# A change to a kernel

A Trainium2 kernel in raw Bass. Each change is traced through the code before it is run; then its result is given, and at the end why.

## The inputs

The reference program's inputs, by name, type and shape:

~~~text
x: float32 [12500, 256]
src: int32 [200000]
dst: int32 [200000]
L0_gnn_W: float32 [256, 256]
L0_gnn_att_src: float32 [4, 64]
L0_gnn_att_dst: float32 [4, 64]
L0_gnn_bias: float32 [256]
L0_gnn_ln_gamma: float32 [256]
L0_gnn_ln_beta: float32 [256]
L0_mix_w_norm1: float32 [256]
L0_mix_w_qkv: float32 [256, 768]
L0_mix_w_out: float32 [256, 256]
L0_mix_b_out: float32 [256]
L0_mix_w_norm2: float32 [256]
L0_ffn_gamma: float32 [256]
L0_ffn_beta: float32 [256]
L0_ffn_Wr: float32 [256, 8]
L0_ffn_br: float32 [8]
L0_ffn_W1: float32 [8, 256, 512]
L0_ffn_b1: float32 [8, 512]
L0_ffn_W2: float32 [8, 512, 256]
L0_ffn_b2: float32 [8, 256]
~~~

## The kernel

This version passes the check below. Parts that the changes do not touch are left out, as marked.

~~~python
from contextlib import ExitStack, contextmanager
import concourse.bass as bass
from concourse import mybir
P = 128
N = 12500
D = 256
E = 200000
TILES = (N + P - 1) // P
TAIL = N - (TILES - 1) * P
NP = TILES * P
GH = 4
GF = D // GH
# ... lines 13 to 16 left out
ROW = D + 2 * GH
WIDE = D + 4 * GH
G = 4
SPAN = G * P
SUPERS = -(-E // SPAN)
RING = 6
TURN = RING * G
# ... lines 24 to 26 left out
PAIRS = SUPERS + WINDOWS - 1
# ... lines 28 to 30 left out
ENTRY = 4
# ... lines 32 to 37 left out
EPART = 125
# ... lines 39 to 42 left out
EXPERTS = 8
HID = 512
HC = HID // P
EX_RING = 4
# ... lines 47 to 53 stand in the diff
BF16 = mybir.dt.bfloat16
U32 = mybir.dt.uint32
# ... lines 56 to 61 left out
def allocate(nc, ctx):
    def sb(name, shape, dt=F32):
        return ctx.enter_context(nc.sbuf_tensor(name, shape, dt))
# ... lines 65 to 67 left out
    s.src_table = nc.dram_tensor("src_table", [P * COLS, 1], I32).ap()
    s.dst_row = nc.dram_tensor("dst_row", [P * COLS, 1], I16).ap()
    s.src_placed = nc.dram_tensor("src_placed", [P * COLS, 1], I32).ap()
# ... lines 71 to 78 stand in the diff
    s.scores = sb("scores", [P, TILES, 2 * GH])
    s.shift = sb("shift", [P, TILES, 2 * GH])
# ... lines 81 to 91 left out
def stage(nc):
    before = nc.snapshot_sems()
# ... lines 94 to 96 left out
def in_step(eng, steps, lag, count, head, ring):
# ... lines 98 to 111 left out
def from_item(eng, sem, n, first, value):
    if not isinstance(n, int) or n >= first:
        eng.wait_ge(sem, value)
def fixed(eng, value):
    return value if isinstance(value, int) else eng.snap(value)
# ... lines 117 to 126 left out
def project(nc, s, x, src_table, dst_row, dst, W, att_src, att_dst, w_norm1, w_qkv):
    with ExitStack() as ctx:
        def sb(name, shape, dt=F32):
            return ctx.enter_context(nc.sbuf_tensor(name, shape, dt))
        def psum(name, shape):
            return ctx.enter_context(nc.psum_tensor(name, shape, F32))
        def sem(name):
            return nc.alloc_semaphore(name=name)
# ... lines 135 to 142 left out
        tmp = sb("tmp", [P, TILES + 1])
# ... lines 144 to 173 left out
        consts = sem("a_consts")
# ... lines 175 to 421 left out
        def sb(name, shape, dt=F32):
            return ctx.enter_context(nc.sbuf_tensor(name, shape, dt))
# ... lines 424 to 435 left out
            def _(sp):
                rows = EPART - 1
                sp.dma_start(here[0:EPART, :], dst.rearrange("(p c) -> p c", p=EPART)).then_inc(dst_in, 16)
                sp.dma_start(behind[0:rows, :], dst[1:1 + rows * ECOL].rearrange("(p c) -> p c", p=rows)).then_inc(dst_in, 16)
                sp.dma_start(behind[rows:EPART, 0:ECOL - 1], dst[1 + rows * ECOL:E].rearrange("(p c) -> p c", p=1)).then_inc(dst_in, 16)
                sp.dma_start(behind[rows:EPART, ECOL - 1:ECOL], dst[E - 1:E].rearrange("(p c) -> p c", p=1)).then_inc(dst_in, 16)
            @block.gpsimd
            def _(g):
                g.wait_ge(signs_ready, 4)
                g.partition_all_reduce(signs_all[:, :], signs[:, :], P, RMAX).then_inc(reduced, 1)
# ... lines 446 to 469 left out
        def sb(name, shape, dt=F32):
            return ctx.enter_context(nc.sbuf_tensor(name, shape, dt))
        def sem(name):
            return nc.alloc_semaphore(name=name)
# ... lines 474 to 477 left out
        before = sb("j_before", [P, P])
        hot = sb("j_hot", [P, P])
        total = sb("j_total", [P, P])
        zeros = sb("j_zeros", [P, P])
# ... lines 482 to 486 left out
        part = sb("j_part", [P, 1])
# ... lines 488 to 499 left out
        counted = sem("j_counted")
# ... lines 501 to 506 left out
            def _(sp):
                with sp.If(faulty(sp, s, 0) != 0):
                    sp.dma_start(every_src[:, :], s.src_table.rearrange("(p c) o -> p (c o)", p=P)).then_inc(edges_in, 16)
                    sp.dma_start(every_dst[:, :], dst_table[:, :]).then_inc(edges_in, 16)
# ... lines 511 to 598 left out
def plan_pairs(nc, s, plan):
    with ExitStack() as ctx:
        def sb(name, shape, dt=F32):
            return ctx.enter_context(nc.sbuf_tensor(name, shape, dt))
        def sem(name):
            return nc.alloc_semaphore(name=name)
# ... lines 605 to 607 left out
        count = sb("count", [P, 512])
        after = sb("after", [P, PAIRS])
# ... lines 610 to 620 left out
        counted = sem("b_counted")
# ... lines 622 to 627 left out
            def _(g):
                g.iota(count[:, :], [[1, 512]], base=0, channel_multiplier=0,
                       allow_small_or_imprecise_dtypes=True).then_inc(counts_set, 1)
                g.wait_ge(peaked, 1)
                g.partition_all_reduce(peak_all[:, :], peak[:, :], P, RMAX).then_inc(reduced, 1)
            @block.tensor
            def _(pe):
                pe.wait_ge(masks, 2)
                pe.matmul(ps_window[:, 0:PAIRS], s.ones[0:WINDOWS, :], after[0:WINDOWS, :], start=True, stop=True)
                pe.matmul(ps_crossed[:, 0:SUPERS + 1], s.ones[0:WINDOWS, :], crossed[0:WINDOWS, :], start=True, stop=True).then_inc(counted, 1)
# ... lines 638 to 673 left out
def shift_by_target(nc, s, plan):
    with ExitStack() as ctx:
        def sb(name, shape, dt=F32):
            return ctx.enter_context(nc.sbuf_tensor(name, shape, dt))
        def sem(name):
            return nc.alloc_semaphore(name=name)
        index = sb("l_index", [P, G], I32)
        targets = sb("l_targets", [P, SPAN], I16)
        rows = sb("l_rows", [P, G, ROW])
# ... lines 683 to 696 left out
        with nc.Block() as block:
            @block.sync
            def _(sp):
                with sp.If(faulty(sp, s, 1) != 0):
                    table = s.src_table.rearrange("(p c) o -> p (c o)", p=P)
                    with sp.Fori(0, PAIRS) as n:
                        past = sp.value_load(plan.entry[0:1, bass.ds(n, 1), 2], min_val=1, max_val=SUPERS)
                        sp.wait_ge(folded, n + 1)
                        sp.dma_start(index[:, :], table[:, bass.ds(past * G - G, G)]).then_inc(edges_in, 16)
                        sp.dma_start(targets[:, :], s.dst_row[bass.ds(past * SPAN - SPAN, SPAN), :].rearrange("n o -> (n o)").partition_broadcast(P))\
                          .then_inc(edges_in, 16)
            @block.gpsimd
            def _(g):
                with g.If(faulty(g, s, 1) != 0):
                    with g.Fori(0, PAIRS) as n:
                        g.wait_ge(edges_in, n * 32 + 32)
                        g.sem_inc(s.wait_seen, 1)
                        for k in range(G):
                            g.indirect_dma_start(rows[:, k, :], None, s.node_rows,
                                                 bass.IndirectOffsetOnAxis(ap=index[:, k:k + 1], axis=0)).then_inc(rows_in, 16)
            @block.tensor
            def _(pe):
                with pe.If(faulty(pe, s, 1) != 0):
                    with pe.Fori(0, PAIRS) as n:
                        pe.wait_ge(wide_ready, n + 1)
                        for k in range(G):
                            for h in range(GH):
                                mm = pe.matmul(ps_wide[:, k, h * P:(h + 1) * P], wide[:, k, h, :], s.ident[:, :], start=True, stop=True)
                        mm.then_inc(turned, 1)
            @block.vector
            def _(v):
                with v.If(faulty(v, s, 1) != 0):
# ... lines 729 to 755 left out
                    v.tensor_tensor(peaks[:, :, :], peaks[:, :, :], s.scores[:, :, GH:2 * GH], ALU.add).then_inc(step, 1)
# ... lines 757 to 763 stand in the diff
        def sem(name):
            return nc.alloc_semaphore(name=name)
        index = sb("index", [P, 2, TURN], I32)
        targets = sb("targets", [P, RING, SPAN], I16)
        rows = sb("rows", [P, RING, G, ROW])
# ... lines 769 to 774 left out
        e2 = sb("e2", [P, 2, G, 2 * GH])
# ... lines 776 to 787 stand in the diff
        arrived = sem("c_arrived")
# ... lines 789 to 806 left out
        with nc.Block() as block:
            @block.sync
            def _(sp):
# ... lines 810 to 835 left out
                with sp.Fori(1, LOOPS) as i:
                    for m in range(UNROLL):
                        track(i * UNROLL + m, m, i * 2 + m // RING)
                for q in range(LOOPS * UNROLL, SUPERS):
# ... lines 840 to 846 stand in the diff
                    if j == 0:
                        g.wait_ge(index_in[b], two_turns * 16 + 16)
                        g.sem_inc(s.wait_seen, 1)
                    if not isinstance(q, int) or q >= RING:
                        g.wait_ge(slot_free, q - (RING - 1))
                        g.sem_inc(s.wait_seen, 1)
                    for k in range(G):
                        g.indirect_dma_start(rows[:, j, k, :], None, s.node_rows,
                                             bass.IndirectOffsetOnAxis(ap=index[:, b, j * G + k:j * G + k + 1], axis=0)).then_inc(rows_in[j], 16)
# ... lines 856 to 907 left out
                def weigh(n, j, turn):
                    here = slot(j)
                    v.wait_ge(w_ready, n + 1)
                    m = msg[:, j % MSGS, :, :]
                    v.tensor_tensor(m[:, :, 0:D].rearrange("p g (h f) -> p g h f", h=GH),
                                    rows[:, bass.ds(here, 1), :, 0:D].rearrange("p j g (h f) -> p (j g) h f", h=GH),
                                    m[:, :, D:SUM].unsqueeze(3).to_broadcast([P, G, GH, GF]), ALU.mult).then_inc(msg_ready, 1)
# ... lines 915 to 922 left out
            def _(act):
# ... lines 924 to 930 left out
                def weights(n, j, turn):
# ... lines 932 to 943 stand in the diff
                def turn_hot(n, j, turn):
                    pe.wait_ge(hotT_ready, n + 1)
                    from_item(pe, hot_ready, n, 2, n - 1)
# ... lines 947 to 969 left out
def combine(nc, s, x, gat_bias, w_out, b_out):
    with ExitStack() as ctx:
        def sb(name, shape, dt=F32):
            return ctx.enter_context(nc.sbuf_tensor(name, shape, dt))
        def psum(name):
            return ctx.enter_context(nc.psum_tensor(name, [P, 2, 512], F32))
        def sem(name):
            return nc.alloc_semaphore(name=name)
# ... lines 978 to 998 left out
        loaded = [sem(f"d_loaded{u}") for u in range(2)]
# ... lines 1000 to 1008 left out
        out_psum = sem("d_out_psum")
        hh_ready = sem("d_hh_ready")
        own_step = sem("d_own_step")
        tile_done = sem("d_tile_done")
        stored = [sem(f"d_stored{u}") for u in range(2)]
        hh_free = sem("d_hh_free")
        with nc.Block() as block:
# ... lines 1016 to 1021 left out
                def load(t, u, rows):
                    sp.wait_ge(tile_done, t + 1)
                    sp.dma_start(h_row[:, u, :], s.node_rows[bass.ds(t * P, P), :]).then_inc(loaded[u], 16)
                    sp.dma_start(q_in[:, u, :], s.queries[bass.ds(t * P, P), :]).then_inc(loaded[u], 16)
                    sp.dma_start(x_row[0:rows, u, :], x[bass.ds(t * P, rows), :]).then_inc(loaded[u], 16)
# ... lines 1027 to 1032 left out
            def _(g):
                g.sem_inc(hh_free, 2)
                g.wait_ge(w_in, 48)
                with g.Fori(0, TILES - 1, 2) as t0:
                    for u in range(2):
                        t = t0 + u
                        g.wait_ge(xn_ready, t + 1)
                        g.tensor_tensor(xn_bias[:, u, :], xn[:, u, :], bias_b[:, :], ALU.add).then_inc(xn_biased, 1)
                        g.tensor_tensor(xn_bout[:, u, :], xn[:, u, :], bout_b[:, :], ALU.add).then_inc(xn_biased, 1)
# ... lines 1042 to 1086 left out
            def _(v):
# ... lines 1088 to 1099 left out
                with v.Fori(0, TILES - 1, 2) as t0:
                    for u in range(2):
# ... lines 1102 to 1123 left out
                        v.wait_ge(own_step, base + 2)
                        v.tensor_tensor(split(own[:, 2, :]), split(own[:, 1, :]), per_head(rden), ALU.mult).then_inc(own_step, 1)
                        v.wait_ge(own_step, base + 3)
                        v.wait_ge(xn_biased, 2 * t + 2)
                        v.tensor_tensor(total, own[:, 2, :], xn_bias[:, u, :], ALU.add).then_inc(own_step, 1)
                        v.wait_ge(own_step, base + 4)
                        v.bn_stats(s.gat_stats[:, bass.ds(t, 1), :].rearrange("p t k -> p (t k)"), total).then_inc(s.gat_stat, 1)
                        v.wait_ge(out_psum, t + 1)
                        v.wait_ge(hh_free, t + 1)
                        v.tensor_tensor(hh[:, u, :], ps_o[:, u, 0:D], xn_bout[:, u, :], ALU.add).then_inc(hh_ready, 1)
                        v.wait_ge(hh_ready, t + 1)
# ... lines 1135 to 1141 stand in the diff
        def sem(name):
            return nc.alloc_semaphore(name=name)
# ... lines 1144 to 1147 left out
        tmp = sb("e_tmp", [P, TILES])
# ... lines 1149 to 1161 left out
        loaded = [sem(f"e_loaded{u}") for u in range(2)]
# ... lines 1163 to 1171 left out
        both_ready = sem("e_both_ready")
        g_step = sem("e_g_step")
# ... lines 1174 to 1179 stand in the diff
                sp.dma_start(gamma_b[:, :], gamma.partition_broadcast(P)).then_inc(w_in, 16)
                sp.dma_start(beta_b[:, :], beta.partition_broadcast(P)).then_inc(w_in, 16)
                sp.dma_start(w2_b[:, :], w_norm2.partition_broadcast(P)).then_inc(w_in, 16)
                sp.sem_inc(tile_done, 2)
                def load(t, u, rows):
# ... lines 1185 to 1195 stand in the diff
                with g.Fori(0, TILES - 1, 2) as t0:
                    for u in range(2):
                        t = t0 + u
                        g.wait_ge(hr_ready, t + 1)
                        g.tensor_tensor(hw[:, u, :], hr[:, u, :], w2_b[:, :], ALU.mult).then_inc(hw_ready, 1)
                        g.wait_ge(hw_ready, t + 1)
                        g.tensor_tensor(both[:, u, :], hw[:, u, :], hh[:, u, :], ALU.add).then_inc(both_ready, 1)
# ... lines 1203 to 1250 left out
def flat(table, t, *cols):
    part = table[(slice(None), bass.ds(t, 1)) + cols]
    return part.rearrange("p t d -> p (t d)") if len(part.shape) == 3 else part
def route(nc, s, gamma, beta, Wr, br):
    with ExitStack() as ctx:
        def sb(name, shape, dt=F32):
            return ctx.enter_context(nc.sbuf_tensor(name, shape, dt))
        def psum(name):
            return ctx.enter_context(nc.psum_tensor(name, [P, 2, 512], F32))
        def sem(name):
            return nc.alloc_semaphore(name=name)
# ... lines 1262 to 1265 left out
        tmp = sb("f_tmp", [P, TILES])
# ... lines 1267 to 1272 left out
        rows = sb("f_rows", [P, 2, D])
# ... lines 1274 to 1284 left out
        lowest = sb("lowest", [P, 2, TILES])
        gap = sb("gap", [P, TILES])
        odds = sb("odds", [P, TILES])
        slot_f = sb("slot_f", [P, 2, TILES])
        zeros = sb("f_zeros", [P, TILES])
        tiles_i = sb("tiles_i", [P, EXPERTS], I32)
        tiles_f = sb("tiles_f", [P, EXPERTS])
# ... lines 1292 to 1299 stand in the diff
        ps_tot = psum("f_ps_tot")
        w_in = sem("f_w_in")
        consts = sem("f_consts")
# ... lines 1303 to 1314 left out
        stored = [sem(f"f_stored{u}") for u in range(2)]
# ... lines 1316 to 1320 left out
        HALF = TILES // 2
        with nc.Block() as block:
            @block.sync
            def _(sp):
# ... lines 1325 to 1329 left out
                with sp.Fori(0, TILES - 1, 2) as t0:
                    for u in range(2):
                        t = t0 + u
                        sp.wait_ge(rows_ready, t + 1)
                        sp.dma_start(s.ffn_in[bass.ds(t * P, P), :], rows[:, u, :]).then_inc(stored[u], 16)
                        sp.wait_ge(stored[u], 8 * t0 + 16)
                        sp.sem_inc(row_free, 1)
            @block.gpsimd
            def _(g):
                g.iota(lane[:, :, :], [[0, TILES], [1, EXPERTS]], base=0, channel_multiplier=0,
                       allow_small_or_imprecise_dtypes=True).then_inc(consts, 1)
                g.iota(tile_id[:, :], [[1, EX_TILES]], base=0, channel_multiplier=0,
# ... lines 1342 to 1349 stand in the diff
            def _(act):
                act.wait_ge(root_in, 1)
                act.activation(root[:, :], tmp[:, :], ACT.Sqrt).then_inc(rooted, 1)
                act.wait_ge(root_in, 2)
                act.activation(root[:, :], tmp[:, :], ACT.Sqrt).then_inc(rooted, 1)
                act.wait_ge(scales, 2)
                def centre(t, u):
                    act.activation(centred[:, u, :], flat(s.sums, t, slice(0, D)), ACT.Identity,
                                   bias=b_in[:, bass.ds(t, 1)], scale=a_in[:, bass.ds(t, 1)]).then_inc(centred_ready, 1)
                def copy_rowsT(t, u):
# ... lines 1360 to 1372 left out
            def _(pe):
                pe.wait_ge(w_in, 64)
                with pe.Fori(0, TILES - 1, 2) as t0:
                    for u in range(2):
                        t = t0 + u
                        pe.wait_ge(rows_ready, t + 1)
                        for c in range(C):
                            mm = pe.transpose(ps_t[:, u, c * P:(c + 1) * P], rows[:, u, c * P:(c + 1) * P], s.ident[:, :])
                        mm.then_inc(rowsT_psum, 1)
                        pe.wait_ge(rowsT_ready, t + 1)
# ... lines 1383 to 1389 stand in the diff
                    pe.matmul(ps_rank[:, k, 0:HALF * EXPERTS], earlier[:, :], part, start=True, stop=True)
                    mm = pe.matmul(ps_tot[:, k, 0:HALF * EXPERTS], s.ones[:, :], part, start=True, stop=True)
                mm.then_inc(ranked, 1)
            @block.vector
            def _(v):
                v.tensor_scalar(tmp[:, :], s.state_var[:, :], 1e-5, None, ALU.add).then_inc(root_in, 1)
                v.wait_ge(rooted, 1)
                v.reciprocal(a_in[:, :], root[:, :]).then_inc(chain, 1)
                v.wait_ge(chain, 1)
                v.tensor_tensor(tmp[:, :], a_in[:, :], a_in[:, :], ALU.mult).then_inc(chain, 1)
# ... lines 1400 to 1410 left out
                with v.Fori(0, TILES - 1, 2) as t0:
                    for u in range(2):
# ... lines 1413 to 1415 left out
                        v.wait_ge(scaled_ready, t + 1)
                        v.wait_ge(row_free, t + 1)
# ... lines 1418 to 1424 stand in the diff
                    n[0] += 1
                    ins.then_inc(step, 1)
                    v.wait_ge(step, n[0])
# ... lines 1428 to 1439 left out
                v.tensor_tensor(gap[:, :], best[:, 1, :], best[:, 0, :], ALU.subtract).then_inc(gap_ready, 1)
                done(v.tensor_tensor(work[:, :, :], picked[0][:, :, :], picked[1][:, :, :], ALU.add))
# ... lines 1442 to 1449 stand in the diff
                    done(v.tensor_copy(totals[:, k * HALF:(k + 1) * HALF, :], ps_tot[:, k, 0:HALF * EXPERTS].rearrange(halves, e=EXPERTS)))
                for e in range(EXPERTS):
                    done(v.tensor_tensor_scan(running[:, :, e], totals[:, :, e], zeros[:, :], 0.0, ALU.add, ALU.add))
# ... lines 1453 to 1458 left out
                for k in range(2):
                    part = slice(k * HALF, (k + 1) * HALF)
                    done(v.tensor_tensor(work[:, part, :], place[:, part, :], ps_rank[:, k, 0:HALF * EXPERTS].rearrange(halves, e=EXPERTS), ALU.add))
                done(v.scalar_tensor_tensor(place[:, :, :], tile_start[:, :].unsqueeze(1).to_broadcast(TE), float(P), work[:, :, :], ALU.mult, ALU.add))
                for k in range(2):
                    done(v.tensor_tensor(work[:, :, :], picked[k][:, :, :], place[:, :, :], ALU.mult))
# ... lines 1465 to 1475 stand in the diff
        indexed = nc.alloc_semaphore(name="g_indexed")
        with nc.Block() as block:
            @block.sync
            def _(sp):
                def load(t, j, turn):
                    row = fixed(sp, t * P)
# ... lines 1482 to 1488 stand in the diff
                def scatter(t, j, turn, count=P):
# ... lines 1490 to 1496 stand in the diff
                                             rows[0:count, j, :], None).then_inc(scattered[j][k], 16)
                def scatter_or_tail(t, j, turn):
                    scatter(t, j, turn, TAIL if isinstance(t, int) and t == TILES - 1 else P)
                in_step(g, [scatter_or_tail], [0], TILES - 1, 5, 4)
                scatter_or_tail(TILES - 1, (TILES - 1) % 4, (TILES - 1) // 4)
# ... lines 1502 to 1508 stand in the diff
        def psum(name):
            return ctx.enter_context(nc.psum_tensor(name, [P, 2, 512], F32))
        def sem(name):
            return nc.alloc_semaphore(name=name)
# ... lines 1513 to 1537 stand in the diff
            return eng.value_load(s.expert_of[0:1, bass.ds(n, 1)], min_val=0, max_val=EXPERTS - 1)
        with nc.Block() as block:
            @block.sync
            def _(sp):
                for e in range(EXPERTS):
                    sp.dma_start(w1[:, e, :].rearrange("p (c n) -> p c n", c=C), W1[e].rearrange("(c p) n -> p c n", p=P)).then_inc(w_in, 16)
                    sp.dma_start(w2[:, e, :].rearrange("p (c n) -> p c n", c=HC), W2[e].rearrange("(c p) n -> p c n", p=P)).then_inc(w_in, 16)
# ... lines 1545 to 1562 stand in the diff
                def turn_rows(n, j, turn):
                    pe.wait_ge(loaded[j], turn * 16 + 16)
# ... lines 1565 to 1589 left out
            def _(act):
                act.wait_ge(w_in, WEIGHTS)
                def gelu(n, j, turn):
                    e = expert(act, n)
                    act.wait_ge(hT_psum, n + 1)
                    for c in range(HC):
                        ins = act.activation(actT[:, j % 2, c, :], ps_hT[:, j % 2, c * P:(c + 1) * P], ACT.Gelu,
                                             bias=b1T[:, bass.ds(e * HC + c, 1)])
# ... lines 1598 to 1600 left out
            def _(v):
                v.wait_ge(w_in, WEIGHTS)
# ... lines 1603 to 1671 stand in the diff
            gamma, beta, Wr, br, W1, b1, W2, b2, out):
    with ExitStack() as ctx:
        def sb(name, shape, dt=F32):
# ... lines 1675 to 1684 stand in the diff
        s.mix_stat = ctx.enter_context(nc.semaphore("mix_stat"))
        with stage(nc):
            project(nc, s, x, src_table, dst_row, dst, W, att_src, att_dst, w_norm1, w_qkv)
        with stage(nc), ExitStack() as plan_ctx:
            plan = Plan()
            plan.window = plan_ctx.enter_context(nc.sbuf_tensor("window", [1, PAIRS], I32))
            plan.entry = plan_ctx.enter_context(nc.sbuf_tensor("pair_entry", [1, PAIRS, ENTRY], I32))
            plan.pairs_before = plan_ctx.enter_context(nc.sbuf_tensor("pairs_before", [1, SUPERS + 1], I32))
            plan.node_id = plan_ctx.enter_context(nc.sbuf_tensor("pair_node_id", [P, PAIRS], F32))
            check_inputs(nc, s, dst)
# ... lines 1695 to 1715 stand in the diff
    from concourse import mybir as _mybir
    from concourse.bass_utils import run_bass_kernel_spmd as _run
    edges = {}
    for name, blank in (("src", 0), ("dst", NO_NODE)):
# ... lines 1720 to 1725 left out
    for name in _INS:
        a = _np.ascontiguousarray(inputs[name])
        arrays[f"in_{name}_dram"] = a
        args.append(nc.dram_tensor(f"in_{name}_dram", a.shape, _mybir.dt.from_np(a.dtype), kind="ExternalInput").ap())
    for i, (shape, dtype) in enumerate(_OUTS):
# ... lines 1731 to 1734 stand in the diff
~~~

## The check

Each version is built for the chip and then run in the instruction-level simulator with its race detector on. The run must end, and the outputs must be finite and agree with the reference within bounds. A version can fail by a data race, a semaphore race, a deadlock, NaN or inf, wrong values, a read of memory that it has not written, or a refusal by the build. The simulator fills memory that was never written with NaN and refuses most reads of bytes that still belong to an earlier tile.

## Change 1, to the kernel above

~~~diff
--- before.py
+++ after.py
@@ -47,7 +47,8 @@
 EX_HEAD = 4
 EX_TILES = (2 * N + EXPERTS * (P - 1)) // P
 EX_TILES = EX_HEAD + -(-(EX_TILES - EX_HEAD) // EX_RING) * EX_RING
-ZERO_TILES = 4
+BLANK_TILES = 4
+XW = D + 4
 F32 = mybir.dt.float32
 I32 = mybir.dt.int32
 I16 = mybir.dt.int16
@@ -71,8 +72,7 @@
     s.dst_placed = nc.dram_tensor("dst_placed", [P * COLS, 1], I16).ap()
     s.mixed = nc.dram_tensor("mixed", [NP, D], F32).ap()
     s.ffn_in = nc.dram_tensor("ffn_in", [NP, D], F32).ap()
-    s.expert_in = nc.dram_tensor("expert_in", [EX_TILES * P, D], F32).ap()
-    s.expert_out = nc.dram_tensor("expert_out", [EX_TILES * P, D], F32).ap()
+    s.expert_in = nc.dram_tensor("expert_in", [EX_TILES * P, XW], F32).ap()
     s.big = sb("big", [P, TILES * SUM])
     s.x_tiles = s.big[:, 0:(TILES + 1) * D].rearrange("p (t d) -> p t d", d=D)
     s.sums = s.big[:, :].rearrange("p (t d) -> p t d", d=SUM)
@@ -757,7 +757,7 @@
                     v.wait_ge(step, PAIRS * STEPS + 1)
                     v.scalar_tensor_tensor(s.shift[:, :, GH:2 * GH], peaks[:, :, :], 0.2, peaks[:, :, :],
                                            ALU.mult, ALU.max).then_inc(step, 1)
-def attend_edges(nc, s, plan):
+def attend_edges(nc, s, plan, out):
     with ExitStack() as ctx:
         def sb(name, shape, dt=F32):
             return ctx.enter_context(nc.sbuf_tensor(name, shape, dt))
@@ -776,12 +776,12 @@
         e3 = sb("e3", [P, 2, G, GH])
         e4 = sb("e4", [P, 2, G, GH])
         msg = sb("msg", [P, MSGS, G, SUM])
-        zeros = sb("c_zeros", [P, ZERO_TILES, D])
+        blank = sb("c_blank", [P, BLANK_TILES, XW])
         ps_hot = ctx.enter_context(nc.psum_tensor("ps_hot", [P, 2, 1024], BF16))
         ps_tgt = ctx.enter_context(nc.psum_tensor("ps_tgt", [P, 2, 512], F32))
         ps_sum = ctx.enter_context(nc.psum_tensor("ps_sum", [P, 2, 512], F32))
-        zeros_set = sem("c_zeros_set")
-        zeros_stored = sem("c_zeros_stored")
+        blank_set = sem("c_blank_set")
+        blank_stored = sem("c_blank_stored")
         index_in = [sem(f"c_index_in{b}") for b in range(2)]
         targets_in = [sem(f"c_targets_in{j}") for j in range(RING)]
         rows_in = [sem(f"c_rows_in{j}") for j in range(RING)]
@@ -840,7 +840,10 @@
                     track(q, q % UNROLL, q // RING, q + RING - KEEP < SUPERS, q // RING + 2 < TURNS)
             @block.gpsimd
             def _(g):
-                g.memset(zeros[:, :, :], 0.0).then_inc(zeros_set, 1)
+                g.memset(blank[:, :, :], 0.0).then_inc(blank_set, 1)
+                g.wait_ge(blank_set, 1)
+                g.iota(blank[:, :, D:D + 1].bitcast(I32).rearrange("p t o -> p (t o)"), [[0, BLANK_TILES]], base=N,
+                       channel_multiplier=1).then_inc(blank_set, 1)
                 def gather(q, m, two_turns):
                     j = m % RING
                     b = m // RING
@@ -932,12 +935,13 @@
                     act.wait_ge(e_bounded, n + 1)
                     from_item(act, sum_psum, n, MSGS, n - (MSGS - 1))
                     act.activation(msg[:, j % MSGS, :, D:SUM], e4[:, j % 2, :, :], ACT.Exp, scale=-1.0).then_inc(w_ready, 1)
-                act.wait_ge(zeros_set, 1)
-                for a in range(0, EX_TILES, ZERO_TILES):
-                    b = min(a + ZERO_TILES, EX_TILES)
-                    act.dma_start(s.expert_in[a * P:b * P, :].rearrange("(t p) d -> p t d", p=P), zeros[:, 0:b - a, :]).then_inc(zeros_stored, 16)
+                act.wait_ge(blank_set, 2)
+                for a in range(0, EX_TILES, BLANK_TILES):
+                    b = min(a + BLANK_TILES, EX_TILES)
+                    act.dma_start(s.expert_in[a * P:b * P, :].rearrange("(t p) d -> p t d", p=P), blank[:, 0:b - a, :]).then_inc(blank_stored, 16)
+                act.dma_start(out[N:N + P, :], blank[:, 0, 0:D]).then_inc(blank_stored, 16)
                 in_pairs(act, [bound, copy_hot, weights], [1, 0, 1])
-                act.wait_ge(zeros_stored, 16 * -(-EX_TILES // ZERO_TILES))
+                act.wait_ge(blank_stored, 16 * (-(-EX_TILES // BLANK_TILES) + 1))
             @block.tensor
             def _(pe):
                 pe.wait_ge(table_ready, 1 + PARTS)
@@ -1135,7 +1139,7 @@
                         v.bn_stats(s.mix_stats[:, bass.ds(t, 1), :].rearrange("p t k -> p (t k)"), hh[:, u, :]).then_inc(s.mix_stat, 1)
                         v.wait_ge(s.mix_stat, t + 1)
                         v.sem_inc(tile_done, 1)
-def join(nc, s, x, gamma, beta, w_norm2):
+def join(nc, s, x, gamma, beta, w_norm2, out):
     with ExitStack() as ctx:
         def sb(name, shape, dt=F32):
             return ctx.enter_context(nc.sbuf_tensor(name, shape, dt))
@@ -1174,6 +1178,7 @@
         tile_done = sem("e_tile_done")
         stat = sem("e_stat")
         stat_agg = sem("e_stat_agg")
+        stored = sem("e_stored")
         with nc.Block() as block:
             @block.sync
             def _(sp):
@@ -1185,11 +1190,22 @@
                     sp.wait_ge(tile_done, t + 1)
                     sp.dma_start(hh[:, u, :], s.mixed[bass.ds(t * P, P), :]).then_inc(loaded[u], 16)
                     sp.dma_start(x_row[0:rows, u, :], x[bass.ds(t * P, rows), :]).then_inc(loaded[u], 16)
-                with sp.Fori(0, TILES - 3, 2) as t0:
-                    load(t0, 0, P)
-                    load(t0 + 1, 1, P)
+                def store(t, rows):
+                    sp.dma_start(out[bass.ds(t * P, rows), :], s.sums[0:rows, bass.ds(t, 1), 0:D].rearrange("p t d -> p (t d)")).then_inc(stored, 16)
+                load(0, 0, P)
+                load(1, 1, P)
+                with sp.Fori(2, TILES - 3, 2) as t0:
+                    for u in range(2):
+                        load(t0 + u, u, P)
+                        store(t0 + (u - 2), P)
                 load(TILES - 2, 0, P)
+                store(TILES - 4, P)
                 load(TILES - 1, 1, TAIL)
+                store(TILES - 3, P)
+                for t in (TILES - 2, TILES - 1):
+                    sp.wait_ge(tile_done, t + 3)
+                    store(t, P if t < TILES - 1 else TAIL)
+                sp.wait_ge(stored, 16 * TILES)
             @block.gpsimd
             def _(g):
                 g.wait_ge(w_in, 48)
@@ -1292,8 +1308,9 @@
         tile_end = sb("tile_end", [P, EXPERTS])
         tile_start = sb("tile_start", [P, EXPERTS])
         earlier = sb("earlier", [P, P])
-        tile_id = sb("tile_id", [1, EX_TILES])
-        owner = sb("f_owner", [1, 2, EX_TILES])
+        tile_id = sb("tile_id", [P, EX_TILES])
+        owner = sb("f_owner", [P, 2, EX_TILES])
+        first_tile = sb("f_first_tile", [1, 2, EX_TILES])
         ps_t = psum("f_ps_t")
         ps_l = psum("f_ps_l")
         ps_rank = psum("f_ps_rank")
@@ -1342,8 +1359,10 @@
                        allow_small_or_imprecise_dtypes=True).then_inc(consts, 1)
                 g.memset(zeros[:, :], 0.0).then_inc(consts, 1)
                 g.memset(owner[:, 0, :], 0.0).then_inc(consts, 1)
+                g.memset(first_tile[:, 0, :], 1.0).then_inc(consts, 1)
+                g.iota(s.tag[:, :, 0:1].bitcast(I32).rearrange("p t o -> p (t o)"), [[P, TILES]], base=0, channel_multiplier=1).then_inc(consts, 1)
                 g.memset(earlier[:, :], 1.0).then_inc(consts, 1)
-                g.wait_ge(consts, 5)
+                g.wait_ge(consts, 7)
                 g.affine_select(out=earlier[:, :], in_=earlier[:, :], compare_op=ALU.is_gt, fill=0.0,
                                 base=0, pattern=[[1, P]], channel_multiplier=-1).then_inc(consts, 1)
             @block.scalar
@@ -1383,7 +1402,7 @@
                         for c in range(C):
                             mm = pe.matmul(ps_l[:, u, 0:EXPERTS], rowsT[:, u, c, :], wr[:, c, :], start=(c == 0), stop=(c == C - 1))
                         mm.then_inc(logit_psum, 1)
-                pe.wait_ge(consts, 6)
+                pe.wait_ge(consts, 8)
                 pe.wait_ge(taken_ready, 1)
                 for k in range(2):
                     part = taken[:, k * HALF:(k + 1) * HALF, :].rearrange("p t e -> p (t e)")
@@ -1418,7 +1437,7 @@
                         v.tensor_tensor(rows[:, u, :], scaled[:, u, :], beta_b[:, :], ALU.add).then_inc(rows_ready, 1)
                         v.wait_ge(logit_psum, t + 1)
                         v.tensor_tensor(flat(logits, t, slice(0, EXPERTS)), ps_l[:, u, 0:EXPERTS], br_b[:, :], ALU.add).then_inc(logit_ready, 1)
-                v.wait_ge(consts, 6)
+                v.wait_ge(consts, 8)
                 v.wait_ge(logit_ready, TILES)
                 n = [0]
                 def done(ins):
@@ -1442,8 +1461,10 @@
                 v.tensor_tensor(taken[:, :, :], work[:, :, :], over_experts(s.valid[:, :]), ALU.mult).then_inc(taken_ready, 1)
                 v.wait_ge(odds_ready, 1)
                 done(v.tensor_scalar(tmp[:, :], odds[:, :], 1.0, None, ALU.add))
-                done(v.reciprocal(s.weight[:, 0, :], tmp[:, :]))
-                done(v.tensor_tensor(s.weight[:, 1, :], odds[:, :], s.weight[:, 0, :], ALU.mult))
+                done(v.reciprocal(gap[:, :], tmp[:, :]))
+                done(v.tensor_copy(s.tag[:, :, 2], gap[:, :]))
+                done(v.tensor_tensor(s.tag[:, :, 3], odds[:, :], gap[:, :], ALU.mult))
+                done(v.tensor_scalar(s.tag[:, :, 1], lowest[:, 0, :], float(EXPERTS), None, ALU.add))
                 v.wait_ge(ranked, 1)
                 halves = "p (t e) -> p t e"
                 for k in range(2):
@@ -1465,11 +1486,18 @@
                     done(v.tensor_reduce(slot_f[:, k, :], work[:, :, :], AX.X, ALU.add))
                 done(v.tensor_copy(s.slot[:, :, :], slot_f[:, :, :]))
                 for e in range(EXPERTS):
-                    done(v.scalar_tensor_tensor(owner[:, 1 - e % 2, :], tile_id[:, :], tile_end[0:1, e:e + 1], owner[:, e % 2, :], ALU.is_ge, ALU.add))
-                done(v.tensor_scalar(s.expert_of[:, :], owner[:, EXPERTS % 2, :], float(EXPERTS - 1), None, ALU.min))
+                    done(v.scalar_tensor_tensor(owner[:, 1 - e % 2, :], tile_id[:, :], tile_end[:, e:e + 1], owner[:, e % 2, :], ALU.is_ge, ALU.add))
+                done(v.tensor_scalar(s.expert_f[:, :], owner[:, EXPERTS % 2, :], float(EXPERTS - 1), None, ALU.min))
+                done(v.tensor_copy(s.expert_of[0:1, :], s.expert_f[0:1, :]))
+                for e in range(EXPERTS):
+                    done(v.tensor_scalar(owner[0:1, 0, :], tile_id[0:1, :], tile_end[0:1, e:e + 1], tiles_f[0:1, e:e + 1], ALU.is_ge, ALU.mult))
+                    done(v.tensor_tensor(first_tile[:, 1 - e % 2, :], first_tile[:, e % 2, :], owner[0:1, 0, :], ALU.add))
+                done(v.tensor_scalar(owner[0:1, 0, :], tile_id[0:1, :], tile_end[0:1, EXPERTS - 1:EXPERTS], 0.0, ALU.subtract, ALU.max))
+                done(v.tensor_tensor(first_tile[:, EXPERTS % 2, :], first_tile[:, EXPERTS % 2, :], owner[0:1, 0, :], ALU.add))
+                done(v.tensor_scalar(s.adds_before[0:1, :], first_tile[:, EXPERTS % 2, :], float(EX_TILES), None, ALU.min))
 def scatter_rows(nc, s):
     with ExitStack() as ctx:
-        rows = ctx.enter_context(nc.sbuf_tensor("g_rows", [P, 4, D], F32))
+        rows = ctx.enter_context(nc.sbuf_tensor("g_rows", [P, 4, XW], F32))
         index = ctx.enter_context(nc.sbuf_tensor("g_index", [P, 4, 2], I32))
         loaded = [nc.alloc_semaphore(name=f"g_loaded{j}") for j in range(4)]
         scattered = [[nc.alloc_semaphore(name=f"g_scattered{j}_{k}") for k in range(2)] for j in range(4)]
@@ -1482,7 +1510,7 @@
                     times = fixed(sp, turn * 16)
                     for k in range(2):
                         from_item(sp, scattered[j][k], t, 4, times)
-                    sp.dma_start(rows[:, j, :], s.ffn_in[bass.ds(row, P), :]).then_inc(loaded[j], 16)
+                    sp.dma_start(rows[:, j, 0:D], s.ffn_in[bass.ds(row, P), :]).then_inc(loaded[j], 16)
                 in_step(sp, [load], [0], TILES, 6, 4)
             @block.gpsimd
             def _(g):
@@ -1490,7 +1518,8 @@
                     g.wait_ge(loaded[j], turn * 16 + 16)
                     g.sem_inc(s.wait_seen, 1)
                     g.tensor_copy(index[:, j, :], s.slot[:, :, bass.ds(t, 1)].rearrange("p k t -> p (k t)")).then_inc(indexed, 1)
-                    g.wait_ge(indexed, t + 1)
+                    g.tensor_copy(rows[:, j, D:XW], s.tag[:, bass.ds(t, 1), :].rearrange("p t k -> p (t k)")).then_inc(indexed, 1)
+                    g.wait_ge(indexed, t * 2 + 2)
                     g.sem_inc(s.wait_seen, 1)
                     for k in range(2):
                         g.indirect_dma_start(s.expert_in, bass.IndirectOffsetOnAxis(ap=index[0:count, j, k:k + 1], axis=0),
@@ -1502,7 +1531,7 @@
                 for j in range(4):
                     for k in range(2):
                         g.wait_ge(scattered[j][k], 16 * len(range(j, TILES, 4)))
-def run_experts(nc, s, W1, b1, W2, b2):
+def run_experts(nc, s, W1, b1, W2, b2, out):
     with ExitStack() as ctx:
         def sb(name, shape, dt=F32):
             return ctx.enter_context(nc.sbuf_tensor(name, shape, dt))
@@ -1513,25 +1542,37 @@
         w1 = sb("w1", [P, EXPERTS, C * HID])
         w2 = sb("w2", [P, EXPERTS, HC * D])
         b1T = sb("b1T", [P, EXPERTS * HC])
-        b2_b = sb("b2_b", [P, EXPERTS, D])
-        rows = sb("x_rows", [P, EX_RING, D])
+        b2_b = s.big[:, 0:EXPERTS * D].rearrange("p (e d) -> p e d", d=D)
+        bias = s.big[:, EXPERTS * D:(EXPERTS + EX_RING) * D].rearrange("p (j d) -> p j d", d=D)
+        outs = s.big[:, (EXPERTS + EX_RING) * D:(EXPERTS + 2 * EX_RING) * D].rearrange("p (j d) -> p j d", d=D)
+        rows = sb("x_rows", [P, EX_RING, XW])
         rowsT = sb("x_rowsT", [P, 2, C, P])
+        gap = sb("x_gap", [P, EX_RING])
+        part = sb("x_part", [P, EX_RING])
+        weight = sb("x_weight", [P, EX_RING])
+        second = sb("x_second", [P, EX_RING])
+        token = sb("x_token", [P, EX_RING], I32)
         w1_now = sb("x_w1_now", [P, 2, C * HID])
         actT = sb("x_actT", [P, 2, HC, P])
-        outs = sb("x_outs", [P, EX_RING, D])
         ps_t = psum("x_ps_t")
         ps_hT = psum("x_ps_hT")
         ps_out = psum("x_ps_out")
         w_in = sem("x_w_in")
         loaded = [sem(f"x_loaded{j}") for j in range(EX_RING)]
-        stored = [sem(f"x_stored{j}") for j in range(EX_RING)]
+        added = [sem(f"x_added{j}") for j in range(EX_RING)]
+        adds_done = sem("x_adds_done")
         rowsT_psum = sem("x_rowsT_psum")
         rowsT_ready = sem("x_rowsT_ready")
+        tags_read = sem("x_tags_read")
+        halfway = sem("x_halfway")
+        weighted = sem("x_weighted")
+        bias_ready = sem("x_bias_ready")
         w1_ready = sem("x_w1_ready")
         hT_psum = sem("x_hT_psum")
         act_ready = sem("x_act_ready")
         out_psum = sem("x_out_psum")
         out_ready = sem("x_out_ready")
+        TRACK = EX_HEAD
         def in_tiles(eng, steps, lag):
             in_step(eng, steps, lag, EX_TILES, EX_HEAD, EX_RING)
         def expert(eng, n):
@@ -1545,18 +1586,29 @@
                     for c in range(HC):
                         sp.dma_start(b1T[:, e * HC + c:e * HC + c + 1], b1[e, c * P:(c + 1) * P].rearrange("(p o) -> p o", o=1)).then_inc(w_in, 16)
                 sp.dma_start(b2_b[:, :, :].rearrange("p e d -> p (e d)"), b2.rearrange("e d -> (e d)").partition_broadcast(P)).then_inc(w_in, 16)
+                sp.sem_inc(adds_done, 1)
                 def load(n, j, turn):
                     row = fixed(sp, n * P)
                     from_item(sp, rowsT_psum, n, EX_RING, n - EX_RING + 1)
+                    from_item(sp, tags_read, n, EX_RING, n * 2 - 2 * EX_RING + 2)
                     sp.dma_start(rows[:, j, :], s.expert_in[bass.ds(row, P), :]).then_inc(loaded[j], 16)
-                def store(n, j, turn):
-                    row = fixed(sp, n * P)
-                    sp.wait_ge(out_ready, n + 1)
-                    sp.dma_start(s.expert_out[bass.ds(row, P), :], outs[:, j, :]).then_inc(stored[j], 16)
-                in_tiles(sp, [load, store], [0, EX_HEAD])
+                def track(n, j, turn):
+                    sp.wait_ge(added[j], turn * 16 + 16)
+                    sp.sem_inc(adds_done, 1)
+                in_tiles(sp, [load, track], [0, TRACK])
+            WEIGHTS = 16 * (EXPERTS * (2 + HC) + 1)
+            @block.gpsimd
+            def _(g):
+                def add_rows(n, j, turn):
+                    before = g.value_load(s.adds_before[0:1, bass.ds(n, 1)], min_val=1, max_val=EX_TILES)
+                    g.wait_ge(out_ready, n + 1)
+                    g.wait_ge(adds_done, before)
+                    g.sem_inc(s.wait_seen, 1)
+                    g.indirect_dma_start(out, bass.IndirectOffsetOnAxis(ap=token[:, j:j + 1], axis=0),
+                                         outs[:, j, :], None, compute_op=ALU.add).then_inc(added[j], 16)
+                in_tiles(g, [add_rows], [0])
                 for j in range(EX_RING):
-                    sp.wait_ge(stored[j], 16 * (EX_TILES // EX_RING))
-            WEIGHTS = 16 * (EXPERTS * (2 + HC) + 1)
+                    g.wait_ge(added[j], 16 * (EX_TILES // EX_RING))
             @block.tensor
             def _(pe):
                 pe.wait_ge(w_in, WEIGHTS)
@@ -1603,69 +1655,35 @@
                 def copy_rowsT(n, j, turn):
                     v.wait_ge(rowsT_psum, n + 1)
                     v.tensor_copy(rowsT[:, j % 2, :, :], ps_t[:, j % 2, 0:D].rearrange("p (c n) -> p c n", c=C)).then_inc(rowsT_ready, 1)
-                def add_bias(n, j, turn):
-                    e = expert(v, n)
-                    v.wait_ge(out_psum, n + 1)
-                    from_item(v, stored[j], n, EX_RING, turn * 16)
-                    v.tensor_tensor(outs[:, j, :], ps_out[:, j % 2, 0:D], flat(b2_b, e, slice(0, D)), ALU.add).then_inc(out_ready, 1)
                 def place_w1(n, j, turn):
                     e = expert(v, n)
                     from_item(v, hT_psum, n, 2, n - 1)
                     v.tensor_copy(w1_now[:, j % 2, :], w1[:, bass.ds(e, 1), :].rearrange("p e n -> p (e n)")).then_inc(w1_ready, 1)
-                in_tiles(v, [copy_rowsT, place_w1, add_bias], [0, 0, 3])
-def finish(nc, s, out):
-    with ExitStack() as ctx:
-        def sb(name, shape, dt=F32):
-            return ctx.enter_context(nc.sbuf_tensor(name, shape, dt))
-        def sem(name):
-            return nc.alloc_semaphore(name=name)
-        rows = sb("k_rows", [P, 4, 2 * D])
-        index = sb("k_index", [P, 4, 2], I32)
-        part = sb("k_part", [P, 2, D])
-        result = sb("k_result", [P, 4, D])
-        gathered = [sem(f"k_gathered{j}") for j in range(4)]
-        indexed = sem("k_indexed")
-        halfway = sem("k_halfway")
-        summed = sem("k_summed")
-        stored = [sem(f"k_stored{j}") for j in range(4)]
-        with nc.Block() as block:
-            @block.gpsimd
-            def _(g):
-                def gather(t, j, turn):
-                    count = TAIL if isinstance(t, int) and t == TILES - 1 else P
-                    from_item(g, summed, t, 4, t - 3)
-                    g.tensor_copy(index[:, j, :], s.slot[:, :, bass.ds(t, 1)].rearrange("p k t -> p (k t)")).then_inc(indexed, 1)
-                    g.wait_ge(indexed, t + 1)
-                    g.sem_inc(s.wait_seen, 1)
-                    for k in range(2):
-                        g.indirect_dma_start(rows[0:count, j, k * D:(k + 1) * D], None, s.expert_out,
-                                             bass.IndirectOffsetOnAxis(ap=index[0:count, j, k:k + 1], axis=0)).then_inc(gathered[j], 16)
-                in_step(g, [gather], [0], TILES - 1, 5, 4)
-                gather(TILES - 1, (TILES - 1) % 4, (TILES - 1) // 4)
-            @block.vector
-            def _(v):
-                def first(t, j, turn):
-                    from_item(v, summed, t, 2, t - 1)
-                    v.wait_ge(gathered[j], turn * 32 + 32)
-                    v.scalar_tensor_tensor(part[:, j % 2, :], rows[:, j, 0:D], s.weight[:, 0, bass.ds(t, 1)],
-                                           flat(s.sums, t, slice(0, D)), ALU.mult, ALU.add).then_inc(halfway, 1)
-                def second(t, j, turn):
-                    v.wait_ge(halfway, t + 1)
-                    from_item(v, stored[j], t, 4, turn * 16)
-                    v.scalar_tensor_tensor(result[:, j, :], rows[:, j, D:2 * D], s.weight[:, 1, bass.ds(t, 1)],
-                                           part[:, j % 2, :], ALU.mult, ALU.add).then_inc(summed, 1)
-                in_step(v, [second, first], [1, 0], TILES, 6, 4)
-            @block.sync
-            def _(sp):
-                def store(t, j, turn):
-                    count = TAIL if isinstance(t, int) and t == TILES - 1 else P
-                    row = fixed(sp, t * P)
-                    sp.wait_ge(summed, t + 1)
-                    sp.dma_start(out[bass.ds(row, count), :], result[0:count, j, :]).then_inc(stored[j], 16)
-                in_step(sp, [store], [0], TILES - 1, 5, 4)
-                store(TILES - 1, (TILES - 1) % 4, (TILES - 1) // 4)
-                for j in range(4):
-                    sp.wait_ge(stored[j], 16 * len(range(j, TILES, 4)))
+                def gates(n, j, turn):
+                    v.wait_ge(loaded[j], turn * 16 + 16)
+                    v.tensor_tensor(gap[:, j:j + 1], rows[:, j, D + 2:D + 3], rows[:, j, D + 3:D + 4], ALU.subtract).then_inc(halfway, 1)
+                    v.tensor_copy(second[:, j:j + 1], rows[:, j, D + 3:D + 4]).then_inc(tags_read, 1)
+                def choose(n, j, turn):
+                    v.wait_ge(halfway, n * 2 + 1)
+                    v.tensor_scalar(part[:, j:j + 1], rows[:, j, D + 1:D + 2], s.expert_f[:, bass.ds(n, 1)], gap[:, j:j + 1],
+                                    ALU.is_equal, ALU.mult).then_inc(halfway, 1)
+                def weigh(n, j, turn):
+                    v.wait_ge(halfway, n * 2 + 2)
+                    v.wait_ge(tags_read, n * 2 + 1)
+                    v.tensor_tensor(weight[:, j:j + 1], part[:, j:j + 1], second[:, j:j + 1], ALU.add).then_inc(weighted, 1)
+                    from_item(v, added[j], n, EX_RING, turn * 16)
+                    v.tensor_copy(token[:, j:j + 1], rows[:, j, D:D + 1].bitcast(I32)).then_inc(tags_read, 1)
+                def weigh_bias(n, j, turn):
+                    e = expert(v, n)
+                    v.wait_ge(weighted, n + 1)
+                    v.tensor_scalar(bias[:, j, :], flat(b2_b, e, slice(0, D)), weight[:, j:j + 1], None, ALU.mult).then_inc(bias_ready, 1)
+                def add_bias(n, j, turn):
+                    v.wait_ge(bias_ready, n + 1)
+                    v.wait_ge(out_psum, n + 1)
+                    from_item(v, added[j], n, EX_RING, turn * 16)
+                    v.scalar_tensor_tensor(outs[:, j, :], ps_out[:, j % 2, 0:D], weight[:, j:j + 1], bias[:, j, :],
+                                           ALU.mult, ALU.add).then_inc(out_ready, 1)
+                in_tiles(v, [gates, copy_rowsT, choose, place_w1, weigh, add_bias, weigh_bias], [0, 0, 0, 0, 0, 3, 2])
 class Plan:
     pass
 def program(nc, x, src_table, dst_row, dst_table, dst, W, att_src, att_dst, gat_bias, ln_gamma, ln_beta, w_norm1, w_qkv, w_out, b_out, w_norm2,
@@ -1675,10 +1693,12 @@
             return ctx.enter_context(nc.sbuf_tensor(name, shape, dt))
         s = allocate(nc, ctx)
         s.fault = sb("fault", [P, 2], I32)
+        s.tag = sb("tag", [P, TILES, XW - D])
+        s.expert_f = sb("expert_f", [P, EX_TILES])
+        s.adds_before = sb("adds_before", [1, EX_TILES], I32)
         s.state_mean = sb("state_mean", [P, TILES])
         s.state_var = sb("state_var", [P, TILES])
         s.slot = sb("slot", [P, 2, TILES], I32)
-        s.weight = sb("weight", [P, 2, TILES])
         s.expert_of = sb("expert_of", [1, EX_TILES], I32)
         s.gat_stat = ctx.enter_context(nc.semaphore("gat_stat"))
         s.wait_seen = ctx.enter_context(nc.semaphore("wait_seen"))
@@ -1695,21 +1715,20 @@
             sort_by_window(nc, s, dst_table)
             plan_pairs(nc, s, plan)
             shift_by_target(nc, s, plan)
-            attend_edges(nc, s, plan)
+            attend_edges(nc, s, plan, out)
         with stage(nc), ExitStack() as stats_ctx:
             s.gat_stats = stats_ctx.enter_context(nc.sbuf_tensor("gat_stats", [P, TILES, 6], F32))
             s.mix_stats = stats_ctx.enter_context(nc.sbuf_tensor("mix_stats", [P, TILES, 6], F32))
             combine(nc, s, x, gat_bias, w_out, b_out)
-            join(nc, s, x, ln_gamma, ln_beta, w_norm2)
+            join(nc, s, x, ln_gamma, ln_beta, w_norm2, out)
             route(nc, s, gamma, beta, Wr, br)
         with stage(nc):
             scatter_rows(nc, s)
-            run_experts(nc, s, W1, b1, W2, b2)
-            finish(nc, s, out)
+            run_experts(nc, s, W1, b1, W2, b2, out)
 _INS = ['x', 'src_table', 'dst_row', 'dst_table', 'dst', 'L0_gnn_W', 'L0_gnn_att_src', 'L0_gnn_att_dst', 'L0_gnn_bias', 'L0_gnn_ln_gamma', 'L0_gnn_ln_beta',
         'L0_mix_w_norm1', 'L0_mix_w_qkv', 'L0_mix_w_out', 'L0_mix_b_out', 'L0_mix_w_norm2',
         'L0_ffn_gamma', 'L0_ffn_beta', 'L0_ffn_Wr', 'L0_ffn_br', 'L0_ffn_W1', 'L0_ffn_b1', 'L0_ffn_W2', 'L0_ffn_b2']
-_OUTS = [((N, D), 'float32')]
+_OUTS = [((N + P, D), 'float32')]
 def kernel(**inputs):
     import numpy as _np
     import concourse.bacc as _bacc
@@ -1731,4 +1750,4 @@
         args.append(nc.dram_tensor(f"out_{i}_dram", shape, _mybir.dt.from_np(_np.dtype(dtype)), kind="ExternalOutput").ap())
     program(nc, *args)
     r = _run(nc, [arrays], core_ids=[0])
-    return r.results[0]["out_0_dram"]
+    return r.results[0]["out_0_dram"][:N]
~~~

### Trace

1. Hunks in order.
- Constants: `BLANK_TILES = 4`, `XW = D + 4` = 260.
- `allocate`: `expert_in` is widened to 260 and `expert_out` goes.
- `attend_edges`: `blank` replaces `zeros`, with an added iota and a zero store to `out[N:N+P]`.
- `join`: stores `s.sums` to `out`, semaphore `stored`.
- `route`: `tile_id` and `owner` on 128 partitions, `first_tile`, `s.tag`, `s.expert_f`, `s.adds_before`; `consts` goes from 5/6 to 7/8.
- `scatter_rows`: rows carry four tag columns.
- `run_experts`: `b2_b`, `bias` and `outs` lie in `s.big`; weights come from tags; accumulating scatter into `out`; semaphores `added`, `adds_done`, `tags_read`, `halfway`, `weighted`, `bias_ready`.
- `finish` is removed; `out` has N+P rows, sliced by `[:N]`.

2. Blank rows. The memset increments `blank_set` to 1, `g.wait_ge(blank_set, 1)` holds the iota, and ACT waits for 2. Column D gets N+p as integer bits; the other columns are 0. EX_TILES: (25000+1016)//128 = 203, rounded to 4+200 = 204, so 51 stores plus one. The final wait is 16·52, which matches. Is the merge `p t o -> p (t o)` with a step of 260 and an inner size 1 acceptable? The unchanged `s.slot[:, :, bass.ds(t, 1)].rearrange("p k t -> p (k t)")` merges the same kind of non-contiguous pair.

3. `join`. TILES = 98, TAIL = 84. `load(t)` waits `tile_done >= t+1`, with 2 given at the start, so the store of t-2 after it has t-1 finished tiles, tile t-2 included. Trip t0=2: load 2 waits 3, meaning tile 0 is done, then store 0. Last trip t0=94: loads 94 and 95, stores 92 and 93. The tail stores 94, 95, then 96 after 99 and 97 after 100. That is 98 stores against `16 * TILES`. Whether `tile_done` follows the write of `s.sums` depends on lines 1203 to 1250, which are left out; the neighbouring `combine` increments it last.

4. `route` counts. Increments are lane, tile_id, zeros, owner, first_tile, tag and earlier = 7, with affine_select the eighth. Both consumers wait for 8. Is `gap` overwritten too early? `v.wait_ge(odds_ready, 1)` precedes its reuse. Tag columns 2 and 3 hold 1/(1+odds) and odds times that, and each write goes through `done`. Column 1 is `lowest[:, 0, :] + 8`; the definition of `lowest` is left out, so its offset is not settled here.

5. `first_tile`. It starts at 1 in index 0; e=0 writes index 1, e=7 writes index 0, and `EXPERTS % 2` = 0 reads it. The value is 1 plus the tile counts of all experts ended before the tile, so 1 + S where S is the expert's first tile. After the last expert the subtract/max term adds tile - tile_end, giving 1+n, at most 204, inside the `value_load` bounds. `owner[0:1, 0, :]` serves as scratch only after `s.expert_f` has been made from it.

6. `scatter_rows`. Two increments per tile, and `wait_ge(indexed, t * 2 + 2)` covers both copies. Refilling slot j waits for `scattered[j][k]` in SP, then `loaded`, so the tag copy cannot overwrite a row still being sent. The token bits are subnormal floats in an fp32-to-fp32 Pool copy. Does that flush them? The Trainium skill does not say for this copy; a same-dtype copy has no arithmetic that changes the value, so a small doubt remains. Later they are read through an I32 view, and at most 12627 is exact in the fp32 path.

7. `run_experts`, Vector order for iteration n: gates(n), copy_rowsT(n), choose(n), place_w1(n), weigh(n), add_bias(n-3), weigh_bias(n-2). `halfway` reaches 2n+1 after gates and 2n+2 after choose; `tags_read` reaches 2n+1 then 2n+2. All waits match. The VectorE page warns that a same-engine read after write needs a semaphore: gap, second, part, weight and bias each have one. Weight slot j is rewritten by weigh(n+4) in iteration n+4, after add_bias(n) in n+3; the wait on `halfway` for choose(n+4) sits between them. Token slot j is rewritten only after `added[j] >= turn * 16`.

8. Rows reuse. load(n) waits `tags_read >= 2(n-4)+2`, which is the token copy of tile n-4, the last tag read; `choose` lies before it through `halfway`. At n=4 the value is 2, correct. `rowsT_psum` covers the transposes.

9. Deadlock? SP does load(n), track(n-4). load(n) needs weigh(n-4), which needs the add of n-8. That add needs `adds_done` of at most 1+(n-8), given by tracks up to n-9, done earlier at iteration n-5. track(n-4) needs add_bias(n-4), run in Vector iteration n-1, whose weigh(n-1) needs the add of n-5. That add needs tracks up to n-6 and add_bias(n-5) of iteration n-2. All these precede. For the last expert's trailing tiles `before` = 1+n needs tracks up to n-1. track(n-4) needs only earlier tracks, so the chain still moves one tile at a time. SP's drain after the last load supplies the rest. How `in_step` forms `turn` for a lag equal to the ring is left out (lines 98 to 111).

10. Concurrent accumulates. The DMA page warns that a second accumulate on the same bytes in flight loses data, and that one DMA must not repeat an index. Within an expert a token occurs once, since its two choices differ. Only the expert's last tile has blank rows, with distinct N+p. Across experts the wait for 1+S covers every earlier tile's full 16 increments through `track`. Blank trailing tiles are serial. One add per slot is in flight, because add_bias(n+4) waits `added[j]`. Accumulate on the GpSimd queue is the permitted route.

11. Is `out` written before it is read by the accumulate? Rows below N come from `join`, waited by `sp.wait_ge(stored, 16 * TILES)`; rows N..N+127 come from ACT's zero store. Both lie in earlier stages. `s.big` is last used as `sums` in `route`; 16·256 = 4096 floats fit its 98·260. `b2_b` is covered by `w_in` at WEIGHTS.

12. Operands. `add_bias` reads one PSUM tensor and one SBUF tensor, with a pointer scalar. `choose` has two pointer scalars of the same dtype, as required. The weight is (e1 == e)·(w0-w1)+w1, right for both choices; blank rows give 0. Space: persistent growth is about 2.4 KiB (1568+816+816-784) plus 1632 bytes in `route`; `run_experts` shrinks. The total cannot be formed.

13. Weighing. No printed fault remains. The riskiest new access is the accumulating scatter into `out`, closed by `g.wait_ge(adds_done, before)` with `before` = 1 + S. What stays open is left-out code (`lowest`, `in_step`, `join`'s write), the small doubt of step 6 about the Pool copy, and space. The forecast is that the version will pass.

Verdict before the run: it passes the check (chance of passing: 79 in 100).

### Result

The version passed the check. It also gave the right result on a Trainium2 chip.

## Why change 1 passed

A near version failed with a data race:

~~~text
RaceCondition: Single-core race (core 0)
READ(out_0_dram) without proper synchronization with prior op WRITE(out_0_dram) that updates x_added0 to 816, but this READ only waited on x_added0 >= 800 since its last clear or decrement (113 increments before that are not counted). Both are SDMA packets (numbered per (queue, engine) ring, over the whole run, in the order their producers registered them): prior is packet #1980 on SWDGE queue 0 (qPoolDynamic) engine 0; current is packet #1981 on SWDGE queue 0 (qPoolDynamic) engine 0: same ring (engine 0), but no packet from #1980 up to (not including) #1981 carries DMB, and a bit on the later [cut]
[cut]
~~~

From that version to this one:

~~~diff
--- before.py
+++ after.py
@@ -1493,4 +1493,6 @@
                     done(v.tensor_scalar(owner[0:1, 0, :], tile_id[0:1, :], tile_end[0:1, e:e + 1], tiles_f[0:1, e:e + 1], ALU.is_ge, ALU.mult))
                     done(v.tensor_tensor(first_tile[:, 1 - e % 2, :], first_tile[:, e % 2, :], owner[0:1, 0, :], ALU.add))
+                done(v.tensor_scalar(owner[0:1, 0, :], tile_id[0:1, :], tile_end[0:1, EXPERTS - 1:EXPERTS], 0.0, ALU.subtract, ALU.max))
+                done(v.tensor_tensor(first_tile[:, EXPERTS % 2, :], first_tile[:, EXPERTS % 2, :], owner[0:1, 0, :], ALU.add))
                 done(v.tensor_scalar(s.adds_before[0:1, :], first_tile[:, EXPERTS % 2, :], float(EX_TILES), None, ALU.min))
 def scatter_rows(nc, s):
~~~

The riskiest place is the accumulating scatter of `add_rows`. The rule is from the DMA page: an accumulate reads its destination and writes it later, and sharing a ring or queue does not put a later read after an earlier write, so the earlier completion must be awaited.

Within one expert's tiles no token repeats, and `1 + S` in `adds_before` orders each expert after all earlier tiles. Tiles past the last expert differ: each holds only blank rows with the same tokens N+p. `g.wait_ge(adds_done, before)` keeps them apart only if `before` grows per tile. The added line with `ALU.subtract, ALU.max` contributes n minus the last `tile_end`, which gives 1+n; `track` increments `adds_done` in tile order after the full 16.

The near version lacks that line and the one adding it, so every trailing tile waits for the same 1 + total. Its message fits: `x_added0` reaches 816 = 51·16, the last add of slot 0, which is tile 200; the READ had awaited only 800, tile 196. The READ is likely tile 201's accumulate, next on the ring; the message does not name the tiles. Message and page agree that the shared ring does not order them.

The trace in hindsight. The forecast was right. Steps 5 and 10 decided it: step 5 recounted the term "giving 1+n", and step 10 stated that "Blank trailing tiles are serial", which is exactly what the near version loses. Steps 3, 4 and 9 rested on left-out lines (the `tile_done` increment in `join`, `lowest`, `in_step`). Step 2 accepted the merged view by likeness to another. Step 6 left open whether the Pool copy keeps the subnormal token bits. The simulator pass settles these and the space for the build and simulator, and the right result on the chip supports the token copy there.

To carry over. When a store becomes an accumulating scatter, list which DMAs can name the same rows, padding tiles with shared dummy rows included, and check that each waits for the full completion of every earlier one.
